# A change to a kernel

A Trainium2 kernel in raw Bass. Each change is traced through the code before it is run; then its result is given, and at the end why.

## The inputs

From the reference program:

~~~python
kernel_name = 'mk_gnn_ffn_d1_gnn_r32_bd2e38'
~~~

The reference program's inputs, by name, type and shape:

~~~text
x: float32 [3125, 256]
src: int32 [53125]
dst: int32 [53125]
L0_gnn_w: float32 [1]
L0_gnn_W1: float32 [64, 256]
L0_gnn_W2: float32 [32, 64]
L0_gnn_W3: float32 [256, 32]
L0_ffn_gamma: float32 [256]
L0_ffn_beta: float32 [256]
L0_ffn_Wr: float32 [256, 8]
L0_ffn_br: float32 [8]
L0_ffn_W1: float32 [8, 256, 512]
L0_ffn_b1: float32 [8, 512]
L0_ffn_W2: float32 [8, 512, 256]
L0_ffn_b2: float32 [8, 256]
~~~

## The kernel

This version passes the check below. Parts that the changes do not touch are left out, as marked.

~~~python
from contextlib import ExitStack
import concourse.bass as bass
from concourse import mybir
from concourse.alu_op_type import AluOpType as ALU
F32 = mybir.dt.float32
BF16 = mybir.dt.bfloat16
I32 = mybir.dt.int32
ACT = mybir.ActivationFunctionType
AX = mybir.AxisListType
P = 128
N = 3125
E = 53125
D = 256
T = 125
NT = N // T
G = 5
NG = NT // G
# ... lines 18 to 29 left out
NX = 8
H = 512
KD, KH = D // P, H // P
# ... lines 33 to 37 left out
BIG = 3.0e38
def build(nc, x, src, dst, gnn_w, gW1, gW2, gW3, gamma, beta, Wr, br, W1, b1, W2, b2, out):
    ctx = ExitStack()
    with ctx:
        def sb(name, shape, dt, where=ctx):
            return where.enter_context(nc.sbuf_tensor(name, shape, dt))
        def sem(name):
            return ctx.enter_context(nc.semaphore(name))
# ... lines 46 to 49 left out
        tok_dram = nc.dram_tensor("token_rows", [N, D], F32, kind="Internal").ap()
        pair_dram = nc.dram_tensor("pair_rows", [2 * N + NB * P, D], F32, kind="Internal").ap()
        res = sb("res", [T, NT, D], F32)
        z = sb("z", [T, NT, F1], F32)
        ident = sb("ident", [P, P], F32)
# ... lines 55 to 62 left out
        eps2 = sb("eps2", [P, 1], F32)
        zeros16 = sb("zeros16", [1, 512], BF16)
        b1_rows = sb("b1_rows", [NX * KH, P], F32)
        b1T = sb("b1T", [P, NX, KH], F32)
        gW1T = sb("gW1T", [P, KD, F1], F32)
        gW2T = sb("gW2T", [F1, F2], F32)
# ... lines 69 to 74 stand in the diff
        logit = sb("logit", [T, NT, NX], F32)
        wgt = sb("wgt", [T, NT, 2], F32)
        thr = sb("thr", [T, NG], F32)
        rounds_f = sb("rounds_f", [1, 4], F32)
# ... lines 79 to 90 stand in the diff
        rounds_ready = sem("rounds_ready")
        xn_ready, var_ready, std_ready, zhi, zrest, zmid = (
            sem(n) for n in ("xn_ready", "var_ready", "std_ready", "zhi", "zrest", "zmid"))
        xnT_psum, xnT_sb, z_psum, z_sb = sem("xnT_psum"), sem("xnT_sb"), sem("z_psum"), sem("z_sb")
        res_ready, zsplit = sem("res_ready"), sem("zsplit")
        key_rel, keyT_psum, keyT_sb = sem("key_rel"), sem("keyT_psum"), sem("keyT_sb")
        onehots, win_psum, win_sb = sem("onehots"), sem("win_psum"), sem("win_sb")
# ... lines 98 to 109 stand in the diff
        xg_in = [sem(f"xg_in{i}") for i in range(4)]
        xgT_psum, xgT_sb, up_psum, up_sb = sem("xgT_psum"), sem("xgT_sb"), sem("up_psum"), sem("up_sb")
        w1_copied, gelu_sb = sem("w1_copied"), sem("gelu_sb")
        down_psum, down_sb = sem("down_psum"), sem("down_sb")
        scattered = [sem(f"scattered{i}") for i in range(4)]
        fin_in = [sem(f"fin_in{g}") for g in range(NG)]
        fin_half, fin_done, out_stored = sem("fin_half"), sem("fin_done"), sem("out_stored")
# ... lines 117 to 121 left out
        xn = sb("xn", [T, 2, G, D], F32, early)
# ... lines 123 to 126 left out
        xnT = sb("xnT", [P, G, KD, T], F32, early)
        zres = sb("zres", [T, NT, F1], F32, early)
        z3 = sb("z3", [T, NT, 3, F1], BF16, early)
        gW1_sb = sb("gW1_sb", [F1, D], F32, early)
# ... lines 131 to 157 left out
        w1_sb = sb("w1_sb", [P, NX, KD, H], F32, lt)
        w2_sb = sb("w2_sb", [P, NX, KH, D], F32, lt)
        b2_sb = sb("b2_sb", [P, NX, D], F32, lt)
        gidx = sb("gidx", [P, NB], I32, lt)
        sidx = sb("sidx", [P, NB], I32, lt)
        ebi = sb("ebi", [1, NB], I32, lt)
        quads_i = sb("quads_i", [1, 1], I32, lt)
        tok = sb("tok", [T, NT, D], F32, lt)
# ... lines 166 to 180 stand in the diff
        mask = sb("mask", [T, 2, NT, NX], F32, route)
        sel = sb("sel", [T, NT, NX], BF16, route)
        top = sb("top", [T, 4, NT], F32, route)
        tot = sb("tot", [P, NX, NT], F32, route)
        blk = sb("blk", [P, 4, NX], F32, route)
        pos = sb("pos", [T, 2, NT], F32, route)
# ... lines 187 to 203 left out
        xg = sb("xg", [P, 4, D], F32, lt)
        xgT = sb("xgT", [P, 2, KD, P], F32, lt)
        w1_now = sb("w1_now", [P, 2, KD, H], F32, lt)
        up = sb("up", [P, 2, KH, P], F32, lt)
        hT = sb("hT", [P, 2, KH, P], F32, lt)
        yb = sb("yb", [P, 4, D], F32, lt)
        lt.close()
        def chain(eng, s):
            st = {"base": 0, "n": 0}
            def done(ins):
                st["n"] += 1
                ins.then_inc(s, 1)
            def settle():
                eng.wait_ge(s, st["base"] + st["n"])
            def start(base):
                st["base"], st["n"] = base, 0
            return done, settle, start, st
        def spread(eng, to, from_, s):
            for p0, p1 in ((0, 112), (112, T)):
# ... lines 223 to 240 stand in the diff
            return flat[:, (g % 3) * n:(g % 3 + 1) * n].rearrange("p (t d) -> p t d", t=G)
        x_t = x.rearrange("(t p) d -> p t d", p=T)
        out_t = out.rearrange("(t p) d -> p t d", p=T)
        tok_t = tok_dram.rearrange("(t p) d -> p t d", p=T)
        pair_t = pair_dram[0:2 * N, :].rearrange("(t p k) d -> p t k d", p=T, k=2)
        block = ctx.enter_context(nc.Block())
# ... lines 247 to 264 left out
        def _(sp):
            sp.dma_start(edge_i[:, 0, :], dst.rearrange("(p c) -> p c", c=EC)).then_inc(L["edges"], 16)
            sp.dma_start(edge_i[:, 1, :], src.rearrange("(p c) -> p c", c=EC)).then_inc(L["edges"], 16)
            sp.dma_start(next_i[0:T - 1, :], dst.rearrange("(p c) -> p c", c=EC)[1:T, 0:1],
                         allow_slow_non_contiguous=True).then_inc(L["nextrow"], 16)
            sp.dma_start(gW1_sb[:], gW1).then_inc(L["small"], 16)
            sp.dma_start(gW2_sb[:], gW2).then_inc(L["small"], 16)
            sp.dma_start(gW3_sb[:], gW3.rearrange("(a p) f -> p a f", p=P)).then_inc(L["small"], 16)
            sp.dma_start(b1_rows[:], b1.rearrange("e (c p) -> (e c) p", p=P)).then_inc(L["small"], 16)
            for g in range(NG):
# ... lines 275 to 280 stand in the diff
            sp.dma_start(kl_dram[0:E, :].rearrange("(p c) k -> p (c k)", c=EC),
                         kl_f[:].rearrange("p c k -> p (c k)")).then_inc(kl_stored, 16)
            sp.dma_start(kl_dram[E:E + CH, :].rearrange("(a c) k -> a (c k)", a=1), pad[:]).then_inc(kl_stored, 16)
            sp.wait_ge(cts_pad, 1)
            sp.wait_ge(rounds_ready, 1)
            n_rounds = sp.value_load(rounds_i[0:1, 0:1], min_val=1, max_val=MAX_ROUNDS)
            with sp.Fori(0, n_rounds) as r:
                def turn(kt, i, par, first=False):
                    sp.wait_ge(win_sb, r * NT * NC + (kt + 1) * NC)
                    sp.nop(nofuse=True)
                    sp.wait_ge(applied, SET + r * NT + (0 if first else kt - 2))
                    sp.nop(nofuse=True)
                    sp.dma_start_transpose(at[:, par, :, :],
                                           cts[:, par, :, :].rearrange("p h d -> p (h d)")).then_inc(at_in[par], 16)
                for kt in range(NBUF):
                    turn(kt, 0, kt, True)
# ... lines 297 to 312 stand in the diff
            for i in range(4):
                sp.wait_ge(scattered[i], 16 * (middle + 3))
            for g in range(NG):
                spread(sp, fin(g), pair_t[:, g * G:(g + 1) * G, :, :].rearrange("p t k d -> p t (k d)"), fin_in[g])
        @block.gpsimd
        def _(pool):
# ... lines 319 to 335 left out
            pool.iota(ex_m8[:], pattern=[[0, NT], [1, NX]], base=-NX, channel_multiplier=0,
# ... lines 337 to 352 left out
            def add_normalised(g):
                grp = slice(g * G, (g + 1) * G)
                pool.wait_ge(xn_ready, (g + 1) * G)
                pool.tensor_tensor(res[:, grp, :], res[:, grp, :], xn[:, g % 2, :, :], ALU.add).then_inc(res_ready, 1)
# ... lines 357 to 360 left out
            for g in range(1, NG):
                add_normalised(g)
            pool.wait_ge(rounds_ready, 1)
            n_rounds = pool.value_load(rounds_i[0:1, 0:1], min_val=1, max_val=MAX_ROUNDS)
            with pool.Fori(0, n_rounds) as r:
                pool.wait_ge(idx_ready, r + 2)
# ... lines 367 to 380 stand in the diff
                pool.nop(nofuse=True)
                pool.indirect_dma_start(out=xg[:, j, :], out_offset=None, in_=tok_dram,
                                        in_offset=bass.IndirectOffsetOnAxis(ap=gcol[:, j:j + 1], axis=0)
                                        ).then_inc(xg_in[j], 16)
            def gather_ahead(b, j):
# ... lines 386 to 410 left out
        def _(act):
            act.wait_ge(c_pe, 1)
            act.copy(gW1T[:].rearrange("p k f -> p (k f)"), psum[:, 7, 0:2 * F1]).then_inc(c_act, 1)
            act.copy(gW2T[:], psum[0:F1, 7, 2 * F1:2 * F1 + F2]).then_inc(c_act, 1)
            act.wait_ge(c_more, 2)
            act.copy(gW3T[0:F2, :], psum[0:F2, 7, 160:160 + D]).then_inc(c_act, 1)
            act.copy(b1T[:].rearrange("p e c -> p (e c)"), psum[:, 7, 416:416 + NX * KH]).then_inc(c_act, 1)
            def deviation(g):
                act.wait_ge(var_ready, g + 1)
                act.activation(std[:, g * G:(g + 1) * G], mv[:, g * G:(g + 1) * G, 1], ACT.Sqrt,
                               bias=eps[0:T, :]).then_inc(std_ready, 1)
            def copy_mid(g):
                act.wait_ge(zrest, g + 1)
                act.copy(z3[:, g * G:(g + 1) * G, 1, :], zres[:, g * G:(g + 1) * G, :]).then_inc(zmid, 1)
            deviation(0)
            for g in range(NG):
                grp = slice(g * G, (g + 1) * G)
                if g + 1 < NG:
                    deviation(g + 1)
                for t in range(G):
                    act.wait_ge(xnT_psum, g * G + t + 1)
                    act.copy(xnT[:, t, :, :].rearrange("p k n -> p (k n)"), psum[:, t, 0:2 * T]).then_inc(xnT_sb, 1)
                act.wait_ge(z_psum, g + 1)
                zp = psum[0:T, 5 + g % 2, 0:G * F1].rearrange("p (t f) -> p t f", f=F1)
                act.copy(z[:, grp, :], zp).then_inc(z_sb, 1)
                act.copy(z3[:, grp, 0, :], zp).then_inc(zhi, 1)
# ... lines 437 to 441 left out
            with act.Fori(0, n_rounds) as r:
                def window(kt, par, c):
# ... lines 444 to 448 left out
                    act.copy(cts[:, par, :, d0:d0 + nw * WD].rearrange("p h (b d) -> p b h d", b=nb),
# ... lines 450 to 460 left out
            def relu_y(g):
                for h, (t0, t1) in enumerate(halves):
                    act.wait_ge(yT_psum, g * 2 + h + 1)
                    act.activation(y1T[:, t0:t1, :].rearrange("p t n -> p (t n)"), psum[0:F1, 4 + h, 0:(t1 - t0) * T],
                                   ACT.Relu).then_inc(yT_sb, 1)
            def relu_h2(g):
                for h, (t0, t1) in enumerate(halves):
                    act.wait_ge(h2_psum, g * 2 + h + 1)
                    act.activation(h2T[0:F2, t0:t1, :].rearrange("p t n -> p (t n)"), psum[0:F2, 4 + h, 0:(t1 - t0) * T],
                                   ACT.Relu).then_inc(h2_sb, 1)
            def deviation2(g):
# ... lines 472 to 497 stand in the diff
            act.wait_ge(slots_ready, 1)
            def copy_w1(b, j):
                e = act.value_load(ebi[0:1, ds(b, 1)], min_val=0, max_val=NX - 1)
                if not (static(b) and b < 2):
                    act.wait_ge(up_psum, b - 1)
                act.copy(w1_now[:, j % 2, :, :].rearrange("p k h -> p (k h)"),
# ... lines 504 to 514 left out
            for g in range(NG):
                act.wait_ge(fin_done, g + 1)
                spread(act, out_t[:, g * G:(g + 1) * G, :], res[:, g * G:(g + 1) * G, :], out_stored)
            act.wait_ge(out_stored, 32 * NG)
        @block.tensor
        def _(pe):
            pe.wait_ge(c_pool, 8)
            pe.wait_ge(c_dve, 2)
            pe.wait_ge(L["small"], 64)
            for k in range(KD):
                pe.transpose(psum[:, 7, k * F1:(k + 1) * F1], gW1_sb[:, k * P:(k + 1) * P], ident[0:F1, 0:F1])
            pe.transpose(psum[0:F1, 7, 2 * F1:2 * F1 + F2], gW2_sb[:], ident[0:F2, 0:F2])
            for k in range(KD):
                last = pe.transpose(psum[0:F2, 7, 160 + k * P:160 + (k + 1) * P], gW3_sb[:, k, :], ident[:])
            last = pe.transpose(psum[:, 7, 416:416 + NX * KH], b1_rows[:], ident[0:NX * KH, 0:NX * KH])
# ... lines 530 to 532 left out
            pe.matmul(psum[0:T, 6, P:P + T], key_f[:, 0:1].broadcast_to([T, T]), ident[0:T, 0:T],
                      start=True, stop=True).then_inc(e_pe, 1)
            pe.wait_ge(c_act, 4)
            for g in range(NG):
                for t in range(G):
                    pe.wait_ge(xn_ready, g * G + t + 1)
                    for k in range(KD):
                        last = pe.transpose(psum[:, t, k * T:(k + 1) * T], xn[:, g % 2, t, k * P:(k + 1) * P], ident[0:T, 0:T])
# ... lines 541 to 543 left out
                for t in range(G):
                    pe.wait_ge(xnT_sb, g * G + t + 1)
                    for k in range(KD):
                        last = pe.matmul(psum[0:T, 5 + g % 2, t * F1:(t + 1) * F1], xnT[:, t, k, :], gW1T[:, k, :],
                                         start=(k == 0), stop=(k == KD - 1))
# ... lines 549 to 551 left out
                if g == 0:
                    pe.wait_ge(e_dve, 5)
                    pe.matmul(psum[0:NG, 7, 0:T], start_f[:, 0:NG], ident[0:T, 0:T], start=True, stop=True)
                    pe.matmul(psum[0:NG, 7, T:T + 1], start_f[0:1, 1:NG + 1], ident[0:1, 0:1],
                              start=True, stop=True).then_inc(e_pe, 1)
                if g == 1:
                    pe.wait_ge(e_dve, 6)
                    pe.matmul(psum[0:1, 7, P:P + NG], largest_size[:], ident[0:NG, 0:NG],
# ... lines 560 to 569 left out
            with pe.Fori(0, n_rounds) as r:
                pe.wait_ge(key_rel, r + 1)
                pe.wait_ge(got_key, (r + 1) * 16 * NG)
                for a in range(2):
                    for g in range(NG):
                        last = pe.transpose(psum[:, 4 + 2 * a + g // 4, (g % 4) * T:(g % 4 + 1) * T], gath[:, g, :, a],
                                            ident[0:T, 0:T])
# ... lines 577 to 603 left out
                            apply(kt - 2, 0, kt - 2, c)
                def tile(kt, i, par):
                    for c in range(NC):
                        window(kt, par, c, False)
                        apply(kt - 2, i if par == 2 else i - 1, (par + 1) % NBUF, c)
                later_tiles(pe, tile)
# ... lines 610 to 616 stand in the diff
                    pe.wait_ge(h2_sb, 2 * g)
                for h, (t0, t1) in enumerate(halves):
                    for t in range(t0, t1):
                        last = pe.transpose(psum[0:F1, 4 + h, (t - t0) * T:(t - t0 + 1) * T], y1[:, g * G + t, :], ident[0:T, 0:T])
                    last.then_inc(yT_psum, 1)
            def second_layer(g):
                for h, (t0, t1) in enumerate(halves):
                    pe.wait_ge(yT_sb, g * 2 + h + 1)
                    pe.matmul(psum[0:F2, 4 + h, 0:(t1 - t0) * T], gW2T[:], y1T[:, t0:t1, :].rearrange("p t n -> p (t n)"),
                              start=True, stop=True).then_inc(h2_psum, 1)
            def third_layer(g):
                for i in range(len(H3)):
                    if g >= 1:
                        pe.wait_ge(h3_used, (g - 1) * len(H3) + i + 1)
                    for t in range(2 * i, min(2 * i + 2, G)):
                        pe.wait_ge(h2_sb, g * 2 + (1 if t < 3 else 2))
# ... lines 633 to 674 stand in the diff
            pe.matmul(psum[:, 5, 0:NT * NX], ones16[0:T, :], selv, start=True, stop=True).then_inc(r_pe, 1)
            pe.matmul(psum[:, 6, 0:2 * NB], ones16[0:1, :], zeros16[:, 0:2 * NB], start=True, stop=True)
            for k in range(2):
                pe.wait_ge(pair_oh, k + 1)
                for t in range(NT):
                    last = pe.matmul(psum[:, 6, 0:2 * NB].rearrange("p (v b) -> p v b", v=2), oh_lane[:, k, t, :],
                                     oh_val[:, k, :, t, :], start=False, stop=True, skip_group_check=True)
                last.then_inc(pair_mm, 1)
            pe.wait_ge(L["experts"], 48)
            pe.wait_ge(slots_ready, 1)
            def turn_x(b, j, i):
                pe.wait_ge(xg_in[j], 16 * (i + 1))
                if not (static(b) and b < 2):
                    pe.wait_ge(xgT_sb, b - 1)
                for k in range(KD):
                    last = pe.transpose(psum[:, 6 + j % 2, k * P:(k + 1) * P], xg[:, j, k * P:(k + 1) * P], ident[:])
                last.then_inc(xgT_psum, 1)
            def up_mm(b, j):
                pe.wait_ge(w1_copied, b + 1)
                pe.wait_ge(xgT_sb, b + 1)
                if not (static(b) and b < 2):
                    pe.wait_ge(up_sb, b - 1)
                for c in range(KH):
                    for k in range(KD):
                        last = pe.matmul(psum[:, j % 2, c * P:(c + 1) * P],
                                         w1_now[:, j % 2, k, c * P:(c + 1) * P],
                                         xgT[:, j % 2, k, :], start=(k == 0), stop=(k == KD - 1))
                last.then_inc(up_psum, 1)
            def down_mm(b, j):
# ... lines 704 to 707 left out
                for k in range(KH):
                    last = pe.matmul(psum[:, 4 + j % 2, 0:D], hT[:, j % 2, k, :], w2_sb[:, ds(e, 1), k, :].rearrange("p a h -> p (a h)"),
# ... lines 710 to 722 left out
        def _(dve):
            done, settle, start, st = chain(dve, link_dve)
            def floor_of(out, in_, add, scale):
                done(dve.tensor_scalar(out, in_, add, scale, ALU.add, ALU.mult))
                settle()
                done(dve.tensor_scalar(out, out, 0.5, MAGIC, ALU.subtract, ALU.add))
                settle()
                done(dve.tensor_scalar(out, out, MAGIC, None, ALU.subtract))
                settle()
            dve.wait_ge(c_pool, 8)
            dve.tensor_scalar(ident[:], iota[:], part[:], None, ALU.is_equal).then_inc(c_dve, 1)
            dve.tensor_scalar(ident16[:], iota[:], part[:], None, ALU.is_equal).then_inc(c_dve, 1)
# ... lines 735 to 737 left out
            dve.wait_ge(L["edges"], 32)
            dve.wait_ge(L["nextrow"], 16)
# ... lines 740 to 744 left out
            dve.scalar_tensor_tensor(key_f[:], edge_f[:, 0, :], float(NT), hi_f[:], ALU.mult, ALU.add).then_inc(e_dve, 1)
            done(dve.tensor_tensor(junk[0:T, 0:EC - 1], edge_f[:, 0, 0:EC - 1], edge_f[:, 0, 1:EC], ALU.is_gt))
            done(dve.scalar_tensor_tensor(kl_f[:, :, 1], hi_f[:], -float(T), edge_f[:, 1, :], ALU.mult, ALU.add))
            done(dve.tensor_tensor(inv[0:T - 1, 1:2], edge_f[0:T - 1, 0, EC - 1:EC], next_f[0:T - 1, :], ALU.is_gt))
            settle()
            done(dve.tensor_reduce(inv[:, 0:1], junk[0:T, 0:EC - 1], AX.X, ALU.add))
# ... lines 751 to 754 left out
            def moments(g):
                dve.wait_ge(x_in[g], 32)
                for t in range(g * G, (g + 1) * G):
                    done(dve.bn_stats(stats[:, t, :], res[:, t, :]))
# ... lines 759 to 762 left out
            def normalise(g):
# ... lines 764 to 767 left out
                done(dve.reciprocal(rstd[:, g * G:(g + 1) * G], std[:, g * G:(g + 1) * G]))
                settle()
                for i, t in enumerate(range(g * G, (g + 1) * G)):
                    dve.tensor_scalar(xn[:, g % 2, i, :], res[:, t, :], mv[:, t, 0:1], rstd[:, t:t + 1],
                                      ALU.subtract, ALU.mult).then_inc(xn_ready, 1)
# ... lines 773 to 775 left out
            done(dve.tensor_scalar(flag[:, 1:2], flag[:, 0:1], -1.0, 1.0, ALU.mult, ALU.add))
# ... lines 777 to 792 left out
            done(dve.scalar_tensor_tensor(cnt[:, 3, :], cnt[:, 1, :], float(EC), cnt[:, 2, :], ALU.mult, ALU.add))
            settle()
            dve.tensor_scalar(start_f[:, 0:NG], cnt[:, 3, :], flag[0:T, 1:2], None, ALU.mult).then_inc(e_dve, 1)
# ... lines 796 to 801 left out
            done(dve.tensor_tensor(size_row[:], start_row[:, 1:T + 1], start_row[:, 0:T], ALU.subtract))
            settle()
            dve.tensor_reduce(largest_size[:], size_row[:], AX.X, ALU.max).then_inc(e_dve, 1)
            def rest_of_hi(g):
                grp = slice(g * G, (g + 1) * G)
                dve.wait_ge(zhi, g + 1)
                dve.tensor_tensor(zres[:, grp, :], z[:, grp, :], z3[:, grp, 0, :], ALU.subtract).then_inc(zrest, 1)
            def rest_of_mid(g):
                grp = slice(g * G, (g + 1) * G)
                dve.wait_ge(zmid, g + 1)
                dve.tensor_tensor(z3[:, grp, 2, :], zres[:, grp, :], z3[:, grp, 1, :], ALU.subtract).then_inc(zsplit, 1)
# ... lines 813 to 816 left out
            done(dve.tensor_reduce(rounds_f[:, 0:1], psum[0:1, 7, P:P + NG], AX.X, ALU.max))
            settle()
            done(dve.tensor_scalar(rounds_f[:, 1:2], rounds_f[:, 0:1], flag[0:1, 1:2], None, ALU.mult))
            settle()
            done(dve.scalar_tensor_tensor(rounds_f[:, 0:1], flag[0:1, 0:1], float(E), rounds_f[:, 1:2], ALU.mult, ALU.add))
# ... lines 822 to 838 left out
            done, settle, start, st = chain(dve, link_round)
# ... lines 840 to 843 left out
            with dve.Fori(0, n_rounds) as r:
                start(r)
                dve.wait_ge(got_key, (r + 1) * 16 * NG)
                dve.tensor_tensor(gath[:, :, :, 0], gath[:, :, :, 0], thr[:].unsqueeze(2).broadcast_to([T, NG, CH]),
                                  ALU.subtract).then_inc(key_rel, 1)
# ... lines 849 to 851 left out
                for a in range(2):
                    for i, (w0, w1) in enumerate(((0, 4 * T), (4 * T, NW))):
                        dve.wait_ge(keyT_psum, r * 4 + 2 * a + i + 1)
                        dve.tensor_copy(keyT[:, a, w0:w1, :], psum[:, 4 + 2 * a + i, 0:w1 - w0].unsqueeze(2).broadcast_to(
                            [P, w1 - w0, 2])).then_inc(keyT_sb, 1)
                dve.wait_ge(keyT_sb, (r + 1) * 4)
                def onehot(kt, par, i):
                    to, a = (oh_lo, 1) if i < 2 else (oh_col, 0)
                    n = P if i < 2 else WC2
                    q0, q1 = ((0, NQ // 2 + 1), (NQ // 2 + 1, NQ))[i % 2]
                    shape = [P, q1 - q0, n // 2, 2]
                    keys = keyT[:, a, ds(kt * NQ + q0, q1 - q0), :]
                    counts = count_up[:, 0:n].rearrange("p (n w) -> p n w", w=2)
                    dve.tensor_tensor(to[:, par, q0:q1, :].rearrange("p q (n w) -> p q n w", w=2),
                                      counts.unsqueeze(1).broadcast_to(shape), keys.unsqueeze(2).broadcast_to(shape),
                                      ALU.is_equal).then_inc(onehots, 1)
# ... lines 868 to 871 left out
                for kt in range(NBUF):
                    for k in range(4):
                        onehot(kt, kt, k)
                later_tiles(dve, tile)
                dve.wait_ge(win_psum, 1 + (r + 1) * NT * NC)
                dve.wait_ge(applied, SET + (r + 1) * NT)
# ... lines 878 to 884 stand in the diff
                                         z[:, g * G:(g + 1) * G, :].rearrange("p t f -> p (t f)"), w_sb[0:T, :],
                                         acc[0:T, g * G * F1:(g + 1) * G * F1], ALU.mult, ALU.add).then_inc(y_ready, 1)
            def residual_group(g):
                for i in range(len(H3)):
                    dve.wait_ge(h3_psum, g * len(H3) + i + 1)
                    for t in range(2 * i, min(2 * i + 2, G)):
                        c = (t % 2) * D
                        last = dve.scalar_tensor_tensor(res[:, g * G + t, :], psum[0:T, H3[i], c:c + D], 0.0,
                                                        res[:, g * G + t, :], ALU.max, ALU.add)
                    last.then_inc(h3_used, 1)
                dve.wait_ge(h3_used, (g + 1) * len(H3))
            def moments2(g):
                for t in range(g * G, (g + 1) * G):
                    done(dve.bn_stats(stats2[:, t, :], res[:, t, :]))
                settle()
# ... lines 900 to 952 stand in the diff
            done(dve.tensor_scalar(top[:, 0, :], top[:, 3, :], 1.0, None, ALU.add))
            settle()
            done(dve.reciprocal(wgt[:, :, 0], top[:, 0, :]))
            settle()
            done(dve.tensor_tensor(wgt[:, :, 1], wgt[:, :, 0], top[:, 3, :], ALU.mult))
            dve.wait_ge(r_pe, 1)
            total = psum[:, 5, 0:NT * NX].rearrange("p (t e) -> p t e", e=NX)
            for e in range(NX):
                done(dve.tensor_tensor_scan(tot[:, e, :], ones[:, 0:NT], total[:, :, e], 0.0, ALU.mult, ALU.add))
            settle()
            floor_of(blk[:, 0, :], tot[:, :, NT - 1], P - 0.5, 1.0 / P)
            done(dve.tensor_tensor_scan(blk[:, 1, :], ones[:, 0:NX], blk[:, 0, :], 0.0, ALU.mult, ALU.add))
            settle()
            done(dve.tensor_tensor(blk[:, 2, :], blk[:, 1, :], blk[:, 0, :], ALU.subtract))
            settle()
            done(dve.tensor_scalar(blk[:, 3, :], blk[:, 2, :], float(P), None, ALU.mult))
            done(dve.tensor_tensor(rt[3][:], psum[0:T, 4, 0:NT * NX].rearrange("p (t e) -> p t e", e=NX),
                                   tot[0:T, :, :].rearrange("p e t -> p t e"), ALU.add))
            settle()
            done(dve.tensor_tensor(rt[2][:], rt[3][:], total[0:T], ALU.subtract))
            settle()
            done(dve.tensor_tensor(rt[3][:], rt[2][:], blk[0:T, 3, :].unsqueeze(1).broadcast_to([T, NT, NX]), ALU.add))
            settle()
            for k in range(2):
                done(dve.tensor_tensor(rt[k][:], mask[:, k, :, :], rt[3][:], ALU.mult))
                settle()
                done(dve.tensor_reduce(pos[:, k, :], rt[k][:], AX.X, ALU.add))
                done(dve.tensor_scalar(pair_no[:, k:k + 1], part[0:T, :], 2.0, float(k), ALU.mult, ALU.add))
            settle()
            floor_of(pblk[:], pos[:], 0.5, 1.0 / P)
            def twice(v):
                return v.unsqueeze(len(v.shape)).broadcast_to(list(v.shape) + [2])
            done(dve.tensor_copy(pblk16[:], twice(pblk[:])))
            done(dve.tensor_copy(tile16[:], twice(tile1[:])))
            for k in range(2):
                done(dve.tensor_scalar(pairno16[:, k, :, :], ones[0:T, 0:2 * NT].rearrange("p (t w) -> p t w", w=2),
                                       pair_no[:, k:k + 1], None, ALU.mult))
            done(dve.scalar_tensor_tensor(plane16[:], twice(pblk[:]), -float(P), twice(pos[:]), ALU.mult, ALU.add))
            settle()
            for k in range(2):
                def over(v, n):
                    return v.unsqueeze(2).broadcast_to([T, NT, n // 2, 2])
                def counts(n):
                    return count_up[0:T, 0:n].rearrange("p (n w) -> p n w", w=2).unsqueeze(1).broadcast_to([T, NT, n // 2, 2])
                def halves_of(v):
                    return v.rearrange("p t (n w) -> p t n w", w=2)
                done(dve.tensor_tensor(halves_of(oh_lane[:, k]), counts(P), over(plane16[:, k], P), ALU.is_equal))
                done(dve.tensor_tensor(halves_of(oh_blk[:, k]), counts(NB), over(pblk16[:, k], NB), ALU.is_equal))
                settle()
                done(dve.tensor_tensor(halves_of(oh_val[:, k, 0]), halves_of(oh_blk[:, k]), over(tile16[:], NB), ALU.mult))
                dve.tensor_tensor(halves_of(oh_val[:, k, 1]), halves_of(oh_blk[:, k]), over(pairno16[:, k], NB),
                                  ALU.mult).then_inc(pair_oh, 1)
            done(dve.tensor_tensor(ebt[:], iota[0:1, 0:NB].unsqueeze(2).broadcast_to([1, NB, NX]),
                                   blk[0:1, 1, :].unsqueeze(1).broadcast_to([1, NB, NX]), ALU.is_ge))
            settle()
            done(dve.tensor_reduce(ebf[:], ebt[:], AX.X, ALU.add))
# ... lines 1009 to 1018 left out
            done(dve.scalar_tensor_tensor(slot[:, 3, :], slot[:, 0, :], float(T), slot[:, 2, :], ALU.mult, ALU.add))
            done(dve.scalar_tensor_tensor(slot[:, 4, :], slot[:, 0, :], float(2 * T), slot[:, 1, :], ALU.mult, ALU.add))
            settle()
            done(dve.tensor_scalar(gidx[:], slot[:, 3, :], -float(T), 0.0, ALU.add, ALU.max))
            done(dve.tensor_scalar(slot[:, 5, :], slot[:, 0, :], 0.0, None, ALU.is_equal))
            done(dve.tensor_scalar(spare_row[:], part[:], float(2 * N + 2 * T), None, ALU.add))
            settle()
            done(dve.tensor_scalar(slot[:, 2, :], iota[:, 0:NB], float(P), spare_row[:], ALU.mult, ALU.add))
            settle()
            done(dve.tensor_tensor(slot[:, 3, :], slot[:, 5, :], slot[:, 2, :], ALU.mult))
            settle()
            done(dve.scalar_tensor_tensor(sidx[:], slot[:, 4, :], -float(2 * T), slot[:, 3, :], ALU.add, ALU.add))
            settle()
            dve.engine_nop().then_inc(slots_ready, 1)
            dve.wait_ge(L["experts"], 48)
            def copy_x(b, j):
# ... lines 1035 to 1041 stand in the diff
                if not (static(b) and b < 2):
                    dve.wait_ge(gelu_sb, b - 1)
                dve.tensor_tensor(up[:, j % 2, :, :], psum[:, j % 2, :].rearrange("p (c n) -> p c n", n=P),
                                  b1T[:, ds(e, 1), :].rearrange("p a c -> p (a c)").unsqueeze(2).broadcast_to([P, KH, P]),
                                  ALU.add).then_inc(up_sb, 1)
            def add_b2(b, j, i):
# ... lines 1048 to 1051 left out
                dve.tensor_tensor(yb[:, j, :], psum[:, 4 + j % 2, 0:D], b2_sb[:, ds(e, 1), :].rearrange("p a h -> p (a h)"),
# ... lines 1053 to 1063 left out
            for g in range(NG):
                dve.wait_ge(fin_in[g], 32)
                for k in range(2):
                    for i in range(G):
                        t = g * G + i
                        last = dve.scalar_tensor_tensor(res[:, t, :], fin(g)[:, i, k * D:(k + 1) * D], wgt[:, t, k:k + 1],
                                                        res[:, t, :], ALU.mult, ALU.add)
# ... lines 1071 to 1075 left out
_OUTS = [((N, D), 'float32')]
def kernel(**inputs):
# ... lines 1078 to 1083 left out
    for name in _INS:
        a = _np.ascontiguousarray(inputs[name])
        arrays[f"in_{name}_dram"] = a
        args.append(nc.dram_tensor(f"in_{name}_dram", a.shape, _mybir.dt.from_np(a.dtype), kind="ExternalInput").ap())
    for i, (shape, dtype) in enumerate(_OUTS):
        dt = _mybir.dt.from_np(_np.dtype(dtype))
        args.append(nc.dram_tensor(f"out_{i}_dram", shape, dt, kind="ExternalOutput").ap())
# ... lines 1091 to 1093 left out
~~~

## The check

Each version is built for the chip and then run in the instruction-level simulator with its race detector on. The run must end, and the outputs must be finite and agree with the reference within bounds. A version can fail by a data race, a semaphore race, a deadlock, NaN or inf, wrong values, a read of memory that it has not written, or a refusal by the build. The simulator fills memory that was never written with NaN and refuses most reads of bytes that still belong to an earlier tile. The race detector takes semaphore waits and drains, with what follows from them, as order. Queue order serves between TensorE's matmuls and transposes, except in the row-tile case below; on another engine it does not order a compute instruction's write after an earlier compute instruction's read, whatever the distance. It also counts as data races, when nothing orders them, two engines on one PSUM bank and 32-partition quadrant, reads included; two matmuls from different row tiles of one tiling mode into one bank and quadrant; and two Pool instructions in which different Q7 cores both read or both write the same 16 partitions, the cores being counted from each operand's start partition. A wait on an engine's compute instruction covers its earlier compute instructions. Most reads of SBUF or PSUM bytes last written under another tensor's name are refused, padding included.

## Change 1, to the kernel above

~~~diff
--- before.py
+++ after.py
@@ -69,6 +69,11 @@
         gW3T = sb("gW3T", [P, D], F32)
         h2T = sb("h2T", [P, G, T], F32)
         wr_sb = sb("wr_sb", [P, KD, NX], F32)
+        wr_gam = sb("wr_gam", [P, KD, NX], F32)
+        br_sb = sb("br_sb", [T, NX], F32)
+        br_bet = sb("br_bet", [T, NX], F32)
+        gamT = sb("gamT", [P, KD], F32)
+        betT = sb("betT", [P, KD], F32)
         w_sb = sb("w_sb", [P, 1], F32)
         tile1 = sb("tile1", [T, NT], F32)
         ex_m8 = sb("ex_m8", [T, NT, NX], F32)
@@ -79,12 +84,11 @@
         rounds_i = sb("rounds_i", [1, 1], I32)
         psum = ctx.enter_context(nc.psum_tensor("psum", [P, 8, 512], F32))
         acc = psum[:, 0:4, :].rearrange("p b c -> p (b c)")
-        L = {n: sem("load_" + n) for n in ("edges", "nextrow", "small", "few", "bcast", "experts")}
+        L = {n: sem("load_" + n) for n in ("edges", "nextrow", "small", "few", "experts")}
         x_in = [sem(f"load_x{g}") for g in range(NG)]
         c_pool, c_dve, c_pe = sem("const_pool"), sem("const_dve"), sem("const_pe")
         c_act, c_more = sem("const_act"), sem("const_more")
         link_dve, link_round, link_late = sem("link_dve"), sem("link_round"), sem("link_late")
-        link_affine = sem("link_affine")
         key_stored, kl_stored = sem("key_stored"), sem("kl_stored")
         e_dve, e_pe, row_got = sem("e_dve"), sem("e_pe"), sem("row_got")
         idx_ready, got_key = sem("idx_ready"), sem("got_key")
@@ -98,12 +102,10 @@
         at_in, applied, cts_pad = [sem(f"at_in{i}") for i in range(NBUF)], sem("applied"), sem("cts_pad")
         y_ready, yT_psum, yT_sb = sem("y_ready"), sem("yT_psum"), sem("yT_sb")
         h2_psum, h2_sb, h3_psum = sem("h2_psum"), sem("h2_sb"), sem("h3_psum")
-        tok_var, tok_std, tok_norm = sem("tok_var"), sem("tok_std"), sem("tok_norm")
+        tok_var, tok_std, tok_scale, tok_norm = sem("tok_var"), sem("tok_std"), sem("tok_scale"), sem("tok_norm")
         h3_used = sem("h3_used")
-        tok_pool, tok_dve = sem("tok_ready_pool"), sem("tok_ready_dve")
         tok_stored, tokT_psum, tokT_sb = sem("tok_stored"), sem("tokT_psum"), sem("tokT_sb")
-        logitT_psum, logitT_sb = sem("logitT_psum"), sem("logitT_sb")
-        logit_psum, logit_sb = sem("logit_psum"), sem("logit_sb")
+        wr_ready, bias_psum, logit_psum = sem("wr_ready"), sem("bias_psum"), sem("logit_psum")
         r_dve, r_pe, r_act = sem("r_dve"), sem("r_pe"), sem("r_act")
         pair_oh, pair_mm = sem("pair_oh"), sem("pair_mm")
         slots_ready, gcol_ready, scol_ready = sem("slots_ready"), sem("gcol_ready"), sem("scol_ready")
@@ -166,15 +168,12 @@
         mlp = ExitStack()
         y1 = sb("y1", [T, NT, F1], F32, mlp)
         y1T = sb("y1T", [F1, G, T], F32, mlp)
-        gam = sb("gam", [T, D], F32, mlp)
-        bet = sb("bet", [T, D], F32, mlp)
-        br_sb = sb("br_sb", [T, NX], F32, mlp)
         stats2 = sb("stats2", [T, NT, 6], F32, mlp)
         mv2 = sb("mv2", [T, NT, 2], F32, mlp)
         std_2 = sb("std_2", [T, NT], F32, mlp)
         rstd2 = sb("rstd2", [T, NT], F32, mlp)
+        shift2 = sb("shift2", [T, NT], F32, mlp)
         tokT = sb("tokT", [P, KD, G, T], F32, mlp)
-        logitT = sb("logitT", [NX, G, T], F32, mlp)
         mlp.close()
         route = ExitStack()
         rt = [sb(f"rt{i}", [T, NT, NX], F32, route) for i in range(4)]
@@ -223,18 +222,15 @@
                 eng.dma_start(to[p0:p1], from_[p0:p1]).then_inc(s, 16)
         FILLED = [len(range(i, NT, NBUF)) for i in range(NBUF)]
         SHARES = ((0, 6), (6, 12), (12, 18), (18, NT))
-        LAG = 4
         H3 = (6, 7, 0)
         TURN = (1, 2)
-        AFFINE_POOL = 3
+        ALL_BUT_LAST = NT - G
         halves = ((0, 3), (3, 5))
         SET = 5
         def at_count(r, i, par):
             return at_in[par], (r * FILLED[par] + i + 1) * 16
         def bank_of(c):
             return 4 + 2 * (c % 2)
-        def tok_ready(g):
-            return (tok_pool, g + 1) if g < AFFINE_POOL else (tok_dve, g + 1 - AFFINE_POOL)
         def fin(g):
             n = G * 2 * D
             flat = (w1_sb if g < 3 else w2_sb)[0:T].rearrange("p e k h -> p (e k h)")
@@ -275,6 +271,9 @@
                 spread(sp, res[:, g * G:(g + 1) * G, :], x_t[:, g * G:(g + 1) * G, :], x_in[g])
             sp.dma_start(wr_sb[:], Wr.rearrange("(a p) e -> p a e", p=P)).then_inc(L["few"], 16)
             sp.dma_start(w_sb[:], gnn_w.rearrange("(a b) -> a b", a=1).broadcast_to([P, 1])).then_inc(L["few"], 16)
+            for to, from_ in ((gamT, gamma), (betT, beta)):
+                sp.dma_start(to[:], from_.rearrange("(k p) -> p k", p=P), allow_slow_non_contiguous=True).then_inc(L["few"], 16)
+            sp.dma_start(br_sb[:], br.rearrange("(a d) -> a d", a=1).broadcast_to([T, NX])).then_inc(L["few"], 16)
             sp.wait_ge(e_dve, 1)
             sp.dma_start(key_dram.rearrange("(p c) -> p c", c=EC), key_f[:]).then_inc(key_stored, 16)
             sp.wait_ge(e_dve, 2)
@@ -297,16 +296,13 @@
                 later_tiles(sp, turn)
             sp.wait_ge(res_ready, NG)
             sp.wait_ge(y_ready, 1)
-            sp.dma_start(gam[:], gamma.rearrange("(a d) -> a d", a=1).broadcast_to([T, D])).then_inc(L["bcast"], 16)
-            sp.dma_start(bet[:], beta.rearrange("(a d) -> a d", a=1).broadcast_to([T, D])).then_inc(L["bcast"], 16)
-            sp.dma_start(br_sb[:], br.rearrange("(a d) -> a d", a=1).broadcast_to([T, NX])).then_inc(L["bcast"], 16)
             sp.dma_start(w1_sb[:].rearrange("p e k h -> p (e k) h"),
                          W1.rearrange("e (k p) h -> p (e k) h", p=P)).then_inc(L["experts"], 16)
             sp.dma_start(w2_sb[:].rearrange("p e k h -> p (e k) h"),
                          W2.rearrange("e (k p) h -> p (e k) h", p=P)).then_inc(L["experts"], 16)
             sp.dma_start(b2_sb[:], b2.rearrange("(a e) h -> a e h", a=1).broadcast_to([P, NX, D])).then_inc(L["experts"], 16)
             for g in range(NG):
-                sp.wait_ge(*tok_ready(g))
+                sp.wait_ge(tok_norm, (g + 1) * G)
                 spread(sp, tok_t[:, g * G:(g + 1) * G, :], tok[:, g * G:(g + 1) * G, :], tok_stored)
             sp.wait_ge(slots_ready, 1)
             middle = middle_quads(sp)
@@ -367,14 +363,6 @@
                 pool.wait_ge(keyT_psum, (r + 1) * 4)
                 pool.nop(nofuse=True)
                 gather_edges()
-            pool.wait_ge(L["bcast"], 48)
-            done, settle, start, st = chain(pool, link_affine)
-            for g in range(AFFINE_POOL):
-                t_ = tok[:, g * G:(g + 1) * G, :]
-                pool.wait_ge(tok_norm, g + 1)
-                done(pool.tensor_tensor(t_, t_, gam[:].unsqueeze(1).broadcast_to([T, G, D]), ALU.mult))
-                settle()
-                pool.tensor_tensor(t_, t_, bet[:].unsqueeze(1).broadcast_to([T, G, D]), ALU.add).then_inc(tok_pool, 1)
             def gather_block(b, j):
                 pool.tensor_copy(gcol[:, j:j + 1], gidx[:, ds(b, 1)]).then_inc(gcol_ready, 1)
                 pool.wait_ge(gcol_ready, b + 1)
@@ -472,26 +460,34 @@
                 act.wait_ge(tok_var, g + 1)
                 act.activation(std_2[:, g * G:(g + 1) * G], mv2[:, g * G:(g + 1) * G, 1], ACT.Sqrt,
                                bias=eps2[0:T, :], scale=1.0 + EPS).then_inc(tok_std, 1)
+            def normalise2(g):
+                act.wait_ge(tok_scale, g + 1)
+                for t in range(g * G, (g + 1) * G):
+                    act.activation(tok[:, t, :], res[:, t, :], ACT.Identity, bias=shift2[:, t:t + 1],
+                                   scale=rstd2[:, t:t + 1]).then_inc(tok_norm, 1)
             def copy_tokT(g):
                 for t in range(G):
                     act.wait_ge(tokT_psum, g * G + t + 1)
                     act.copy(tokT[:, :, t, :], psum[:, TURN[(g * G + t) % len(TURN)], 0:KD * T].rearrange(
                         "p (k n) -> p k n", k=KD)).then_inc(tokT_sb, 1)
-            def copy_logitT(g):
-                for h, (t0, t1) in enumerate(halves):
-                    act.wait_ge(logitT_psum, g * 2 + h + 1)
-                    act.copy(logitT[:, t0:t1, :].rearrange("p t n -> p (t n)"), psum[0:NX, 4 + h, 0:(t1 - t0) * T]).then_inc(logitT_sb, 1)
+            act.wait_ge(L["few"], 80)
+            for k in range(KD):
+                last = act.activation(wr_gam[:, k, :], wr_sb[:, k, :], ACT.Copy, scale=gamT[:, k:k + 1])
+            last.then_inc(wr_ready, 1)
             relu_y(0)
-            for k in range(NG + LAG):
-                if k < NG:
-                    relu_h2(k)
+            relu_h2(0)
+            for k in range(NG + 1):
                 if k + 1 < NG:
                     relu_y(k + 1)
-                if 0 <= k - 1 < NG:
+                if k >= 1:
                     deviation2(k - 1)
-                if 0 <= k - LAG < NG:
-                    copy_tokT(k - LAG)
-                    copy_logitT(k - LAG)
+                    normalise2(k - 1)
+                if k + 1 < NG:
+                    relu_h2(k + 1)
+                if k >= 1:
+                    if k >= 2:
+                        act.wait_ge(logit_psum, k - 1)
+                    copy_tokT(k - 1)
             act.wait_ge(r_dve, 1)
             act.activation(top[:, 3, :], top[:, 3, :], ACT.Exp).then_inc(r_act, 1)
             act.wait_ge(L["experts"], 48)
@@ -610,7 +606,7 @@
                 for kt in (NT - 2, NT - 1):
                     for c in range(NC):
                         apply(kt, kt // NBUF, kt % NBUF, c)
-            pe.wait_ge(L["few"], 32)
+            pe.wait_ge(L["few"], 80)
             def turn_y(g):
                 pe.wait_ge(y_ready, g + 1)
                 if g >= 1:
@@ -633,42 +629,42 @@
                         c = (t % 2) * D
                         last = pe.matmul(psum[0:T, H3[i], c:c + D], h2T[:, t, :], gW3T[:], start=True, stop=True)
                     last.then_inc(h3_psum, 1)
-            def router_group(g):
-                pe.wait_ge(*tok_ready(g))
+            def turn_tokens(g):
                 for t in range(G):
                     i = g * G + t
+                    pe.wait_ge(tok_norm, i + 1)
                     if i >= len(TURN):
                         pe.wait_ge(tokT_sb, i + 1 - len(TURN))
                     for k in range(KD):
                         last = pe.transpose(psum[:, TURN[i % len(TURN)], k * T:(k + 1) * T], tok[:, i, k * P:(k + 1) * P], ident[0:T, 0:T])
                     last.then_inc(tokT_psum, 1)
-                if g >= 1:
-                    turn_logits(g - 1)
-                for h, (t0, t1) in enumerate(halves):
-                    pe.wait_ge(tokT_sb, g * G + t1)
+            def logits(g):
+                for t in range(G):
+                    pe.wait_ge(tokT_sb, g * G + t + 1)
+                    c = P + (g * G + t) * NX
                     for k in range(KD):
-                        last = pe.matmul(psum[0:NX, 4 + h, 0:(t1 - t0) * T], wr_sb[:, k, :],
-                                         tokT[:, k, t0:t1, :].rearrange("p t n -> p (t n)"), start=(k == 0), stop=(k == KD - 1))
-                    last.then_inc(logitT_psum, 1)
-            def turn_logits(g):
-                pe.wait_ge(logitT_sb, 2 * (g + 1))
-                for t in range(G):
-                    c = P + (g * G + t) * NX
-                    last = pe.transpose(psum[0:T, 3, c:c + NX], logitT[:, t, :], ident[0:NX, 0:NX])
+                        last = pe.matmul(psum[0:T, 3, c:c + NX], tokT[:, k, t, :], wr_gam[:, k, :], start=(k == 0), stop=(k == KD - 1))
                 last.then_inc(logit_psum, 1)
             turn_y(0)
-            for k in range(NG + LAG):
-                if k < NG:
-                    second_layer(k)
+            second_layer(0)
+            for k in range(NG + 2):
                 if k + 1 < NG:
                     turn_y(k + 1)
+                if 0 <= k - 2:
+                    logits(k - 2)
                 if k == 0:
                     pe.wait_ge(y_ready, NG)
+                    pe.wait_ge(wr_ready, 1)
+                    for i in range(KD):
+                        last = pe.matmul(psum[0:T, 3, P - NX:P], betT[:, i:i + 1].broadcast_to([P, T]), wr_sb[:, i, :],
+                                         start=(i == 0), stop=(i == KD - 1))
+                    last.then_inc(bias_psum, 1)
                 if k < NG:
                     third_layer(k)
-                if 0 <= k - LAG < NG:
-                    router_group(k - LAG)
-            turn_logits(NG - 1)
+                if k + 1 < NG:
+                    second_layer(k + 1)
+                if 0 <= k - 1 < NG:
+                    turn_tokens(k - 1)
             pe.wait_ge(r_dve, 2)
             selv = sel[:].rearrange("p t e -> p (t e)")
             pe.matmul(psum[0:T, 4, 0:NT * NX], later[0:T, 0:T], selv, start=True, stop=True)
@@ -878,7 +874,7 @@
                 assert st["n"] == 1, st["n"]
             dve.wait_ge(got_key, (n_rounds + 1) * 16 * NG)
             done, settle, start, st = chain(dve, link_late)
-            dve.wait_ge(L["few"], 32)
+            dve.wait_ge(L["few"], 80)
             dve.wait_ge(res_ready, NG)
             def y_group(g):
                 dve.scalar_tensor_tensor(y1[:, g * G:(g + 1) * G, :].rearrange("p t f -> p (t f)"),
@@ -900,53 +896,49 @@
                 for t in range(g * G, (g + 1) * G):
                     last = dve.bn_aggr(mv2[:, t, :], stats2[:, t, :])
                 last.then_inc(tok_var, 1)
-            def normalise2(g):
+            def scales2(g):
+                grp = slice(g * G, (g + 1) * G)
                 dve.wait_ge(tok_std, g + 1)
-                done(dve.reciprocal(rstd2[:, g * G:(g + 1) * G], std_2[:, g * G:(g + 1) * G]))
-                settle()
-                for t in range(g * G, (g + 1) * G):
-                    last = dve.tensor_scalar(tok[:, t, :], res[:, t, :], mv2[:, t, 0:1], rstd2[:, t:t + 1],
-                                             ALU.subtract, ALU.mult)
-                last.then_inc(tok_norm, 1)
-            def affine(g):
-                t_ = tok[:, g * G:(g + 1) * G, :]
-                dve.wait_ge(L["bcast"], 48)
-                dve.wait_ge(tok_norm, g + 1)
-                done(dve.tensor_tensor(t_, t_, gam[:].unsqueeze(1).broadcast_to([T, G, D]), ALU.mult))
-                settle()
-                dve.tensor_tensor(t_, t_, bet[:].unsqueeze(1).broadcast_to([T, G, D]), ALU.add).then_inc(tok_dve, 1)
+                done(dve.reciprocal(rstd2[:, grp], std_2[:, grp]))
+                settle()
+                dve.scalar_tensor_tensor(shift2[:, grp], mv2[:, grp, 0], -1.0, rstd2[:, grp], ALU.mult, ALU.mult).then_inc(tok_scale, 1)
             for g in range(NG):
                 y_group(g)
+            dve.wait_ge(bias_psum, 1)
+            done(dve.tensor_tensor(br_bet[:], psum[0:T, 3, P - NX:P], br_sb[:], ALU.add))
             for k in range(NG + 1):
+                if k >= 1:
+                    scales2(k - 1)
                 if k < NG:
                     residual_group(k)
                     moments2(k)
-                if k >= 1:
-                    normalise2(k - 1)
-                    if k - 1 >= AFFINE_POOL:
-                        affine(k - 1)
+            def top_two(t0, t1):
+                ts, n = slice(t0, t1), t1 - t0
+                shape = [T, n, NX]
+                def over_experts(v):
+                    return v.unsqueeze(2).broadcast_to(shape)
+                def largest(k, v, m, a):
+                    done(dve.tensor_reduce(m, v, AX.X, ALU.max))
+                    settle()
+                    done(dve.tensor_tensor(rt[0][:, ts, :], v, over_experts(m), ALU.is_equal))
+                    settle()
+                    done(dve.tensor_tensor(rt[1][:, ts, :], rt[0][:, ts, :], ex_m8[:, ts, :], ALU.mult))
+                    settle()
+                    done(dve.tensor_reduce(a, rt[1][:, ts, :], AX.X, ALU.min))
+                    settle()
+                    done(dve.tensor_tensor(mask[:, k, ts, :], ex_m8[:, ts, :], over_experts(a), ALU.is_equal))
+                    settle()
+                done(dve.tensor_tensor(logit[:, ts, :], psum[0:T, 3, P + t0 * NX:P + t1 * NX].rearrange("p (t e) -> p t e", e=NX),
+                                       br_bet[:].unsqueeze(1).broadcast_to(shape), ALU.add))
+                settle()
+                largest(0, logit[:, ts, :], top[:, 0, ts], top[:, 1, ts])
+                done(dve.scalar_tensor_tensor(rt[2][:, ts, :], mask[:, 0, ts, :], -BIG, logit[:, ts, :], ALU.mult, ALU.add))
+                settle()
+                largest(1, rt[2][:, ts, :], top[:, 2, ts], top[:, 1, ts])
+            dve.wait_ge(logit_psum, NG - 1)
+            top_two(0, ALL_BUT_LAST)
             dve.wait_ge(logit_psum, NG)
-            dve.tensor_tensor(logit[:], psum[0:T, 3, P:P + NT * NX].rearrange("p (t e) -> p t e", e=NX),
-                              br_sb[:].unsqueeze(1).broadcast_to([T, NT, NX]), ALU.add).then_inc(logit_sb, 1)
-            dve.wait_ge(logit_sb, 1)
-            def over_experts(v):
-                return v.unsqueeze(2).broadcast_to([T, NT, NX])
-            def largest(k, v, m, a):
-                done(dve.tensor_reduce(m, v, AX.X, ALU.max))
-                settle()
-                done(dve.tensor_tensor(rt[0][:], v, over_experts(m), ALU.is_equal))
-                settle()
-                done(dve.tensor_tensor(rt[1][:], rt[0][:], ex_m8[:], ALU.mult))
-                settle()
-                done(dve.tensor_reduce(a, rt[1][:], AX.X, ALU.min))
-                settle()
-                done(dve.tensor_tensor(mask[:, k, :, :], ex_m8[:], over_experts(a), ALU.is_equal))
-                settle()
-            largest(0, logit[:], top[:, 0, :], top[:, 1, :])
-            done(dve.scalar_tensor_tensor(rt[2][:].rearrange("p t e -> p (t e)"), mask[:, 0, :, :].rearrange("p t e -> p (t e)"),
-                                          -BIG, logit[:].rearrange("p t e -> p (t e)"), ALU.mult, ALU.add))
-            settle()
-            largest(1, rt[2][:], top[:, 2, :], top[:, 1, :])
+            top_two(ALL_BUT_LAST, NT)
             dve.tensor_tensor(top[:, 3, :], top[:, 2, :], top[:, 0, :], ALU.subtract).then_inc(r_dve, 1)
             dve.tensor_tensor(sel[:], mask[:, 0, :, :], mask[:, 1, :, :], ALU.add).then_inc(r_dve, 1)
             dve.wait_ge(r_act, 1)
@@ -1035,7 +1027,10 @@
                 dve.wait_ge(xgT_psum, b + 1)
                 if not (static(b) and b < 2):
                     dve.wait_ge(up_psum, b - 1)
-                dve.tensor_copy(xgT[:, j % 2, :, :].rearrange("p k n -> p (k n)"), psum[:, 6 + j % 2, 0:D]).then_inc(xgT_sb, 1)
+                for k in range(KD):
+                    last = dve.tensor_scalar(xgT[:, j % 2, k, :], psum[:, 6 + j % 2, k * P:(k + 1) * P], gamT[:, k:k + 1],
+                                             betT[:, k:k + 1], ALU.mult, ALU.add)
+                last.then_inc(xgT_sb, 1)
             def add_b1(b, j):
                 e = dve.value_load(ebi[0:1, ds(b, 1)], min_val=0, max_val=NX - 1)
                 dve.wait_ge(up_psum, b + 1)
~~~

### Trace

1. The hunks in order.
- Persistent SBUF gains `wr_gam`, `br_sb`, `br_bet`, `gamT`, `betT`.
- Semaphores: `bcast`, `link_affine`, `tok_pool`, `tok_dve`, the `logitT_*` pair and `logit_sb` go. `tok_scale`, `wr_ready`, `bias_psum` come.
- The `mlp` stack loses `gam`, `bet`, `br_sb`, `logitT` and gains `shift2`.
- SP: three more loads on `few`; `tok` is stored after `tok_norm`.
- Pool: the affine block goes.
- ACT: `wr_gam` is built, `normalise2` moves here, and the order of the stages changes.
- PE: logits go straight into bank 3 columns 128 to 327, the bias into columns 120 to 127.
- DVE: `scales2`, `br_bet`, and `top_two` in two parts.
- DVE `copy_x`: gamma and beta are applied to the transposed tokens.

2. Loads on `few`: `wr_sb`, `w_sb`, `gamT`, `betT`, `br_sb` are 5 x 16 = 80. ACT, PE and DVE all wait for 80, so no partial count is used. ACT then writes `wr_gam`; its last increment gives `wr_ready` = 1, which PE awaits at k = 0 before any logits. The new names are written under their own names before they are read.

3. Does the new stage order deadlock? ACT runs relu_y(0), relu_h2(0), relu_y(1), relu_h2(1), then for k = 1 relu_y(2), deviation2(0), normalise2(0), relu_h2(2), copy_tokT(0). PE runs turn_y(0), second(0), turn_y(1), bias, third(0), second(1), then turn_y(2), third(1), second(2), turn_tokens(0). turn_y(2) needs `h2_sb` 4, given by relu_h2(1). deviation2(0) needs moments2(0), which needs third(0) only. normalise2(0) needs `scales2(0)`, which DVE runs first at k = 1. In turn_tokens(0), t = 2 needs `tokT_sb` 1, and copy_tokT(0) gives it. At k = 2 logits(0) needs `tokT_sb` 1 to 5, all given at ACT's k = 1. At the end, k = 5, copy_tokT(4) awaits `logit_psum` 4, which logits(3) gives at PE's k = 5, before turn_tokens(4). No cycle appears.

4. `tokT` reuse: copy_tokT(k-1) follows `act.wait_ge(logit_psum, k - 1)`, so for group 1 (k = 2) the wait is for 1, logits(0) complete. For group 4 it is 4, logits(3) complete. The single buffer is protected. Banks 1 and 2 alternate: transpose i waits for `tokT_sb` i + 1 - 2, the copy of transpose i - 2, which used the same bank.

5. The bias in bank 3: PE first waits for `y_ready` NG = 5, so DVE has finished reading `acc` there. The first psum rows of the constants section show 2*F1 + F2 ending at column 160 at most, and `acc` takes 25*F1 columns over banks 0 to 3. With F1 = 64, which fits those columns, `acc` ends at bank 3 column 63, clear of 120. DVE reads the bias after `bias_psum` 1. The next PE write to bank 3 is logits(0), which needs `tokT_sb` 1, hence `tok_norm` 1, hence `tok_scale` 1, which DVE raises after the `br_bet` read. That pair is ordered by the chain of waits.

6. Arithmetic: `tok` is res*rstd - mean*rstd. Logits are tok @ (gamma*Wr), plus beta @ Wr, plus br, equal to the old affine product. `copy_x` applies gamma and beta per feature, which lies on partitions after the transpose, so `gamT[:, k]` fits. `shift2` reads `rstd2` after `settle()`. ACT reads both after `tok_scale`. The values agree.

7. Is the memory under the route stack dead when `top_two(0, 20)` starts? Route starts where `mlp` started: four `rt` of 800 bytes would take 3200, `mask`, `sel`, `top` 2400 more in total, so 5600. `y1` takes 25*64*4 = 6400 bytes, so these writes hit `y1` only. PE read `y1` for group 4 in turn_y(4), long before `h3_psum` of group 4, which DVE has awaited. `tokT`, still in use, lies beyond. This closes by extent (on F1 = 64).

8. The early half of the selection. DVE runs:
`dve.wait_ge(logit_psum, NG - 1)` then `top_two(0, ALL_BUT_LAST)`, with ALL_BUT_LAST = 25 - 5 = 20. Its first instruction reads `psum[0:T, 3, P + t0 * NX:P + t1 * NX]`, bank 3 columns 128 to 287, partitions 0 to 124. `logit_psum` = 4 comes from logits(3), at PE's k = 5.
PE then goes on: turn_tokens(4) at k = 5, and at k = 6 logits(4), which writes `psum[0:T, 3, c:c + NX]` with c = 128 + 20*8 = 288 up to 327. That is bank 3 again, the same four quadrants, in disjoint columns.

9. Does anything order logits(4) after the DVE read? Its waits are `tokT_sb` 21 to 25. These come from ACT's copy_tokT(4), which awaits `logit_psum` 4 and `tokT_psum` 21 to 25. turn_tokens(4) awaits `tok_norm` 21 to 25, raised by ACT after `tok_scale` 5. DVE raises `tok_scale` 5 in `scales2(4)` at its k = 5, the last trip, before the `top_two` call. The read's own increment is `link_late`, through `done`, and PE and ACT do not wait for it. The next DVE signal PE awaits is `r_dve` 2, after logits(4). So no path runs from the read to the write.

10. Does anything order the write before the read? Only `logit_psum` 5 would, and DVE awaits that after the first `top_two`. The pair is unordered in both directions. The Trainium skill's PSUM page says that two engines on one bank and quadrant collide even in disjoint columns, and asks for guarding by bank and quadrant. The old code waited for all NG groups before its only read of the bank. The second read, after `logit_psum` 5, is safe, since logits(4) is the last write to bank 3 at that stage.

11. Other places: `sp.wait_ge(tok_norm, (g + 1) * G)` counts 5 per group, matching five increments. The Pool block's removal takes its `bcast` and `tok_norm` waits with it, and the gathers keep their own semaphores in left-out lines. Normalise2's reads of `res` come after the residual writes through `tok_var` and `tok_std`.

12. Weighing: counts, stage order and arithmetic hold. The fault is the DVE read of bank 3 in `top_two(0, 20)` against the matmuls of logits(4) in the same bank and quadrants, unordered by any semaphore whatever the timing. It should be reported as a data race before any output is compared.

Verdict before the run: it fails with a data race (chance of passing: 5 in 100).

### Result

The version failed with a data race.

~~~text
PsumBankConflict: PSUM bank conflict (core 0): PE WRITE(psum) and the earlier DVE READ(psum) both use PSUM bank 3, partitions 0-31, and nothing orders them: the earlier instruction is DVE instruction #338 and engine PE is only synchronized with DVE instructions through #337.
Prior Instruction I-4554 : DVE TensorTensor wait:S[logit_psum]>=4 out=[dt.float32@logit_set:[[200, 125], [1, 160]]] in=[dt.float32@psum_set+1664:[[4096, 125], [1, 160]], dt.float32@br_bet_set:[[8, 125], [0, 20], [1, 8]]] op=AluOpType.add  update:S[link_late]++1
Current Instruction I-2961 :  PE Matmult wait:S[tokT_sb]>=21 out=[dt.float32@psum_set+1824:[[4096, 125], [1, 8]]] in=[dt.float32@wr_gam_set:[[16, 128], [1, 8]], dt.float32@tokT_set:[[1250, 128], [1, 125]]] start_tensor_calc=True stop_tensor_calc=False tile_size=(128, 128) tile_position=(0, 0) 
~~~

## Trying a fix

Steps 8 to 10 found it. DVE #338 is the `top_two(0, 20)` add at `logit_psum` 4, offset 1664 (bank 3, column 128); the PE matmul at `tokT_sb` 21 writes offset 1824 (column 288). PE needs a signal from that read before `logits(4)`.

~~~diff
--- before.py
+++ after.py
@@ -107,4 +107,5 @@
         tok_stored, tokT_psum, tokT_sb = sem("tok_stored"), sem("tokT_psum"), sem("tokT_sb")
         wr_ready, bias_psum, logit_psum = sem("wr_ready"), sem("bias_psum"), sem("logit_psum")
+        logit_sb = sem("logit_sb")
         r_dve, r_pe, r_act = sem("r_dve"), sem("r_pe"), sem("r_act")
         pair_oh, pair_mm = sem("pair_oh"), sem("pair_mm")
@@ -640,4 +641,6 @@
                     last.then_inc(tokT_psum, 1)
             def logits(g):
+                if g == NG - 1:
+                    pe.wait_ge(logit_sb, 1)
                 for t in range(G):
                     pe.wait_ge(tokT_sb, g * G + t + 1)
@@ -929,7 +932,7 @@
                     done(dve.tensor_tensor(mask[:, k, ts, :], ex_m8[:, ts, :], over_experts(a), ALU.is_equal))
                     settle()
-                done(dve.tensor_tensor(logit[:, ts, :], psum[0:T, 3, P + t0 * NX:P + t1 * NX].rearrange("p (t e) -> p t e", e=NX),
-                                       br_bet[:].unsqueeze(1).broadcast_to(shape), ALU.add))
-                settle()
+                dve.tensor_tensor(logit[:, ts, :], psum[0:T, 3, P + t0 * NX:P + t1 * NX].rearrange("p (t e) -> p t e", e=NX),
+                                  br_bet[:].unsqueeze(1).broadcast_to(shape), ALU.add).then_inc(logit_sb, 1)
+                dve.wait_ge(logit_sb, 1 if t0 == 0 else 2)
                 largest(0, logit[:, ts, :], top[:, 0, ts], top[:, 1, ts])
                 done(dve.scalar_tensor_tensor(rt[2][:, ts, :], mask[:, 0, ts, :], -BIG, logit[:, ts, :], ALU.mult, ALU.add))
~~~

The first add raises `logit_sb` to 1, so `logits(4)` starts after the bank read. That add needs only `logits(3)` and `scales2(4)`, neither of which needs `logits(4)`, so no cycle forms. The second increment follows `logit_psum` 5, hence PE's wait, so it cannot race. The `link_late` chain counts only its own instructions. The main risk is a later fault in selection or the expert stage that the stop hid. Chance of passing: 88 in 100.

The patched version passed the check.

The pass confirms that `logits(4)` ordered after the early add satisfies the check, with no cycle and no second fault behind the first. It does not show a chip's behaviour, since the patched version was not run on a chip. The patch cures the fault. It gives up only the overlap of that one add with `logits(4)`; the rest of the first `top_two` stays free to run beside those matmuls. No other printed place needs mending.

## Why change 1 failed

The deciding rule is in the check's text and in the Trainium skill's PSUM page: two engines on one bank and 32-partition quadrant conflict even at disjoint columns. By that page, accesses that overlap in time raise `PSUM_COLLISION` and can return wrong data, so a run on a chip could be harmed. The original kernel was protected by its single read of the logits after `dve.wait_ge(logit_psum, NG)`, when PE had finished writing them.

The trace in hindsight. Steps 8 and 9 and step 10's finding that the pair is unordered decided it, and they hold. Step 10 is wrong to call the old logits read the old code's only read of the bank: on step 5's extent, `y_group(4)` also reads `acc` in bank 3, and `pe.wait_ge(y_ready, NG)` orders that read before the logits. Step 5's extent of `acc` and step 7's overlap of `y1` rest on F1 = 64, which is not printed, and step 11 leaves the gathers' waits to left-out lines. Step 5's chain for the bias read is sound on the printed code, and the patched version passed with that chain unchanged. The pass also speaks for the stage order and counts of steps 3 and 4, which the patch left as they were.

To carry over. When one late read of a PSUM bank is split so that part of it runs before the last matmuls into that bank and any of the same 32-partition quadrants, check for a wait or a chain of waits from that early read to the next TensorE write there, even where the columns are disjoint.
